# A change to a kernel

A Trainium2 kernel in raw Bass. Each change is traced through the code before it is run; then its result is given, and at the end why.

## The inputs

The reference program's inputs, by name, type and shape:

~~~text
L0_attn_x: float32 [16, 256, 128]
L0_attn_x_r: float32 [1, 1, 128]
L0_attn_x_w: float32 [1, 1, 128]
L0_attn_x_k: float32 [1, 1, 128]
L0_attn_x_v: float32 [1, 1, 128]
L0_attn_x_a: float32 [1, 1, 128]
L0_attn_x_g: float32 [1, 1, 128]
L0_attn_W_r: float32 [128, 128]
L0_attn_W_w: float32 [128, 128]
L0_attn_W_k: float32 [128, 128]
L0_attn_W_v: float32 [128, 128]
L0_attn_W_a: float32 [128, 128]
L0_attn_W_g: float32 [128, 128]
L0_attn_W_out: float32 [128, 128]
L0_attn_b_out: float32 [128]
L0_attn_gn_w: float32 [128]
L0_attn_gn_b: float32 [128]
L0_ffn_Wg: float32 [4, 128, 4]
L0_ffn_bg: float32 [4, 4]
L0_ffn_W1: float32 [4, 128, 512]
L0_ffn_b1: float32 [4, 512]
L0_ffn_W2: float32 [4, 512, 128]
L0_ffn_b2: float32 [4, 128]
~~~

## The kernel

This version passes the check below.

~~~python
import numpy as np
import concourse.bass as bass
from concourse import mybir
from contextlib import ExitStack
D = 128
SEQS, LEN = 16, 256
TOK = SEQS * LEN
E, F, R = 4, 512, 4
FT = F // D
BLK = 512
NB = TOK // BLK
TPB = BLK // D
RP = 32
RT = BLK // RP
TURNS = R * NB
STEPS = TURNS * E
PASSES = TURNS // 2
GRP, GW = 16, 8
LN_EPS = 1e-5
GN_EPS = 0.00064
RSQRT_SEED = float(0x5F3759DF)
WARM_UP = 40
SPLIT_PASSES = 3
TAIL_PASS = PASSES - 3
DMA = 16
SPLITS = 5
MIX_FROM, MIX_EVERY = 15, 7
QUADS = 4
def batch_of(k):
    return k if k < NB else NB + (k - NB) // QUADS
WG_AT = (QUADS - 1) * RP
P_R, P_W, P_K, P_V, P_A, P_G = range(6)
assert PASSES == SEQS and BLK == 2 * LEN
def mixer_gated_experts(nc, x, proj_t, mixes, wout_t, chan_vecs, wg, bg, w1, b1, w2, b2, cw_scratch, out):
    f32 = mybir.dt.float32
    f32r = mybir.dt.float32r
    i32 = mybir.dt.int32
    ALU = mybir.AluOpType
    ACT = mybir.ActivationFunctionType
    AX = mybir.AxisListType
    with ExitStack() as ctx:
        def sb(name, shape, dt=f32):
            return ctx.enter_context(nc.sbuf_tensor(name, shape, dt))
        def bank(name):
            return ctx.enter_context(nc.psum_tensor(name, [128, 512], f32))
        def sem(name):
            return ctx.enter_context(nc.semaphore(name))
        xn_t = sb("xn_t", [128, SEQS, LEN + 1])
        cur = sb("cur", [128, TOK])
        w1_hi, w1_lo = sb("w1_hi", [128, E, F], f32r), sb("w1_lo", [128, E, F], f32r)
        w2_hi, w2_lo = sb("w2_hi", [128, E * FT, D], f32r), sb("w2_lo", [128, E * FT, D], f32r)
        pj_hi, pj_lo = sb("pj_hi", [128, 6, D], f32r), sb("pj_lo", [128, 6, D], f32r)
        wo_hi, wo_lo = sb("wo_hi", [128, D], f32r), sb("wo_lo", [128, D], f32r)
        wg_c = sb("wg_c", [128, R, E])
        wg_hl = sb("wg_hl", [128, R, 2 * E], f32r)
        wg_pad = sb("wg_pad", [128, WG_AT + 128], f32r)
        b1_c = sb("b1_c", [128, E * FT])
        b2_c = sb("b2_c", [128, E])
        bg_b = sb("bg_b", [128, R * E])
        vec = sb("vec", [128, 3])
        gnw4, gnb2 = sb("gnw4", [128, 1]), sb("gnb2", [128, 1])
        mix = sb("mix", [128, 6])
        ident = sb("ident", [128, 128])
        cur_hi, cur_lo = sb("cur_hi", [128, SPLITS, BLK], f32r), sb("cur_lo", [128, SPLITS, BLK], f32r)
        g = sb("g", [128, 2, FT * BLK])
        g_hi, g_lo = sb("g_hi", [128, 2, FT * BLK], f32r), sb("g_lo", [128, 2, FT * BLK], f32r)
        tmp = sb("tmp", [128, 2, BLK])
        cw_b = sb("cw_b", [128, 2, BLK * E])
        lgt = sb("lgt", [128, RT, RP])
        lg = sb("lg", [128, RT * E])
        ahead = sb("ahead", [128, RT, E, E])
        rank = sb("rank", [128, RT * E])
        half_sel = sb("half_sel", [128, RT * E])
        sel_l = sb("sel_l", [128, RT * E])
        sel_sum = sb("sel_sum", [128, RT])
        lg_d = sb("lg_d", [128, RT * E])
        lg_th = sb("lg_th", [128, RT * E])
        cw_e = sb("cw_e", [128, E, RP])
        cw = sb("cw", [128, 2, E * RP])
        xx = sb("xx", [128, LEN])
        xm = sb("xm", [128, 2, LEN])
        xm_hi, xm_lo = sb("xm_hi", [128, 2, 2, LEN], f32r), sb("xm_lo", [128, 2, 2, LEN], f32r)
        rw, ag, kv = sb("rw", [128, 2, LEN]), sb("ag", [128, 2, LEN]), sb("kv", [128, 2, LEN])
        uk, u, dec = sb("uk", [128, LEN]), sb("u", [128, LEN]), sb("dec", [128, LEN])
        st = sb("st", [128, LEN])
        mixed = st
        gsum, gvar = sb("gsum", [128, 2 * GRP]), sb("gvar", [128, 2 * GRP])
        cen, sq = sb("cen", [128, 2 * D]), sb("sq", [128, 2 * D])
        y0, y1, yt = sb("y0", [128, 2 * GRP]), sb("y1", [128, 2 * GRP]), sb("yt", [128, 2 * GRP])
        rt, mn = sb("rt", [128, 2 * GRP]), sb("mn", [128, 2 * D])
        gn = sb("gn", [128, LEN])
        gated = gn
        go_hi, go_lo = sb("go_hi", [128, LEN], f32r), sb("go_lo", [128, LEN], f32r)
        stats = sb("stats", [128, 2 * TPB, 6])
        mean, mdif, veps, rstd = (sb(n, [128, 2 * TPB]) for n in ("mean", "mdif", "veps", "rstd"))
        th, o, xr = (sb(n, [128, 2, BLK]) for n in ("th", "o", "xr"))
        z = th
        xn_st = o
        w1_raw = g[:, 0, :].rearrange("p (e f) -> p e f", e=E)
        w2_raw = g[:, 1, :].rearrange("p (t h) -> p t h", h=D)
        proj_raw = cw_b[:, 1, 0:6 * D].rearrange("p (k j) -> p k j", k=6)
        wo_raw = cw_b[:, 1, 6 * D:7 * D]
        hb = [bank(f"h_bank{i}") for i in range(FT)]
        yb = [bank(f"y_bank{i}") for i in range(2)]
        rb = bank("r_bank")
        pb = bank("p_bank")
        x_loaded = [sem(f"x_loaded{c}") for c in range(NB)]
        w1_loaded = [sem(f"w1_loaded{e}") for e in range(E)]
        w2_loaded, mixw_loaded = sem("w2_loaded"), sem("mixw_loaded")
        gate_loaded, small_loaded = sem("gate_loaded"), sem("small_loaded")
        wg_split, gates_padded = sem("wg_split"), sem("gates_padded")
        made = sem("made")
        hi_split = sem("hi_split")
        lo_split = sem("lo_split")
        rstd_ready = sem("rstd_ready")
        xn_ready = sem("xn_ready")
        edge_zeroed, summed = sem("edge_zeroed"), sem("summed")
        cur_split = sem("cur_split")
        up_done = sem("up_done")
        gelu_done = sem("gelu_done")
        g_hi_done = sem("g_hi_done")
        g_lo_done = sem("g_lo_done")
        down_done = sem("down_done")
        combined = sem("combined")
        r_full, r_empty = sem("r_full"), sem("r_empty")
        p_full, p_empty = sem("p_full"), sem("p_empty")
        lgd_ready, lgth_ready = sem("lgd_ready"), sem("lgth_ready")
        cw_ready, cw_saved = sem("cw_ready"), sem("cw_saved")
        cwb_ready = [sem(f"cwb_ready{q}") for q in range(2)]
        xm_ready = sem("xm_ready")
        m_ready, mn_ready, go_ready = sem("m_ready"), sem("mn_ready"), sem("go_ready")
        dve_step = sem("dve_step")
        th_ready, z_ready = sem("th_ready"), sem("z_ready")
        x_again = [sem(f"x_again{q}") for q in range(2)]
        stored = [sem(f"stored{q}") for q in range(2)]
        def as_f32(ap):
            return ap.bitcast(f32)
        def norm_scale(engine, off, tiles):
            for c in tiles:
                h, t = c // TPB, c % TPB
                ins = engine.tensor_scalar(xn_st[:, h, t * D:(t + 1) * D], cur[:, off + c * D:off + (c + 1) * D],
                                           mean[:, c:c + 1], rstd[:, c:c + 1], ALU.subtract, ALU.mult)
                if t == TPB - 1:
                    ins.then_inc(xn_ready, 1)
        GATEW, SMALL, MIXW = 2, 4, 2
        J_RW, J_AG, J_KV, J_MIXED, J_MN, J_S = range(6)
        JOBS = 6
        def norming(i):
            return i < SPLIT_PASSES
        def ending(i):
            return i >= TAIL_PASS
        def routed(i):
            return SPLIT_PASSES <= i <= TAIL_PASS and i % 2 == 1
        def kinds_of(i):
            kinds = []
            if i < SPLIT_PASSES:
                kinds += ["logits_odd", "norm_even", "logits_even", "norm_odd"]
            if i == SPLIT_PASSES:
                kinds += ["logits_odd"]
            if ending(i):
                kinds += ["end_even"]
            if routed(i):
                kinds += ["logits_four"]
            if ending(i):
                kinds += ["end_odd"]
            if i == PASSES - 1:
                kinds += ["end_6"]
            return kinds
        R_BEFORE = 3
        r_jobs = {}
        for i in range(PASSES):
            for name in kinds_of(i):
                r_jobs[i, name] = R_BEFORE + len(r_jobs)
        r_jobs[PASSES - 1, "end_7"] = R_BEFORE + len(r_jobs)
        def end_job(b):
            i = TAIL_PASS + b // 2
            if i < PASSES:
                return r_jobs[i, "end_odd" if b % 2 else "end_even"]
            return r_jobs[PASSES - 1, f"end_{b}"]
        def mixers_at(s):
            return [(m, s - MIX_FROM - MIX_EVERY * m) for m in range(SEQS) if 0 <= s - MIX_FROM - MIX_EVERY * m < 8]
        def splits_at(i, t):
            if norming(i):
                return {3: (2 * i + 2,), 7: (2 * i + 3,)}.get(t, ())
            if i == SPLIT_PASSES:
                return {1: (2 * i + 2, 2 * i + 3), 3: (2 * i + 4, 2 * i + 5)}.get(t, ())
            if i <= TAIL_PASS:
                return {1: (2 * i + 4,), 3: (2 * i + 5,)}.get(t, ())
            return ()
        block = ctx.enter_context(nc.Block())
        @block.sync
        def _(sp):
            def load_x(c):
                sp.dma_start(cur[:, c * BLK:(c + 1) * BLK].rearrange("p (t d) -> p t d", t=TPB),
                             x[c * BLK:(c + 1) * BLK, :].rearrange("(t p) d -> p t d", p=128)).then_inc(x_loaded[c], DMA)
            load_x(0)
            load_x(1)
            for e in range(E):
                sp.dma_start(w1_raw[:, e, :], w1[e]).then_inc(w1_loaded[e], DMA)
            sp.dma_start(w2_raw, w2.rearrange("e (t p) h -> p (e t) h", p=128)).then_inc(w2_loaded, DMA)
            sp.dma_start(b1_c[:, :], b1).then_inc(small_loaded, DMA)
            sp.dma_start(vec[:, :], chan_vecs).then_inc(small_loaded, DMA)
            sp.dma_start(mix[:, :], mixes).then_inc(small_loaded, DMA)
            sp.dma_start(b2_c[:, :], b2).then_inc(small_loaded, DMA)
            sp.dma_start(wo_raw, wout_t).then_inc(mixw_loaded, DMA)
            sp.dma_start(proj_raw, proj_t.rearrange("d (k j) -> d k j", k=6)).then_inc(mixw_loaded, DMA)
            for c in range(2, NB):
                load_x(c)
            def spread_gates(k):
                q, n = k % 2, batch_of(k)
                row = RP * (k % QUADS if k >= NB else 0)
                sp.wait_ge(cw_ready, n + 1)
                if k >= 2:
                    sp.wait_ge(combined, 2 + E * (k - 1))
                sp.dma_start(cw_scratch[q].rearrange("p c -> (p c)").rearrange("(e t c) -> t e c", e=E, t=RT),
                             cw[row:row + RT, n % 2, :].rearrange("t (e c) -> t e c", e=E)).then_inc(cw_saved, DMA)
                sp.wait_ge(cw_saved, DMA * (k + 1))
                sp.dma_start(cw_b[:, q, :],
                             cw_scratch[q].rearrange("p c -> (p c)").partition_broadcast(128)).then_inc(cwb_ready[q], DMA)
            def load_x_again(b):
                if b >= 2:
                    sp.wait_ge(r_empty, end_job(b - 2) + 1)
                sp.dma_start(xr[:, b % 2, :].rearrange("p (t d) -> p t d", t=TPB),
                             x[b * BLK:(b + 1) * BLK, :].rearrange("(t p) d -> p t d", p=128)).then_inc(x_again[b % 2], DMA)
            def store(b):
                sp.wait_ge(r_empty, end_job(b) + 1)
                sp.dma_start(out[b * BLK:(b + 1) * BLK, :].rearrange("(t p) d -> p t d", p=128),
                             o[:, b % 2, :].rearrange("p (t d) -> p t d", t=TPB)).then_inc(stored[b % 2], DMA)
            spread_gates(0)
            for i in range(TAIL_PASS):
                spread_gates(2 * i + 1)
                spread_gates(2 * i + 2)
            for i in range(TAIL_PASS, PASSES):
                b = 2 * (i - TAIL_PASS)
                load_x_again(b)
                load_x_again(b + 1)
                spread_gates(2 * i + 1)
                store(b)
                if i < PASSES - 1:
                    spread_gates(2 * i + 2)
                else:
                    load_x_again(NB - 2)
                store(b + 1)
            load_x_again(NB - 1)
            store(NB - 2)
            store(NB - 1)
            for q in range(2):
                sp.wait_ge(stored[q], DMA * (NB // 2))
        @block.gpsimd
        def _(pool):
            pool.memset(ident[:, :], 0.0).then_inc(made, 1)
            pool.memset(ahead[:, :, :, :], 0.0).then_inc(made, 1)
            pool.wait_ge(made, 2)
            pool.affine_select(out=ident[:, :], in_=ident[:, :], compare_op=ALU.not_equal, fill=1.0,
                               base=0, pattern=[[-1, 128]], channel_multiplier=1).then_inc(made, 1)
            pool.memset(cw_e[:, :, :], 0.0).then_inc(gates_padded, 1)
            pool.memset(xn_t[:, :, 0:1], 0.0).then_inc(edge_zeroed, 1)
            for e in range(E):
                pool.wait_ge(hi_split, e + 1)
                nc.gpsimd.tensor_tensor(w1_lo[:, e, :], w1_raw[:, e, :], as_f32(w1_hi[:, e, :]),
                                        ALU.subtract).then_inc(lo_split, 1)
            for e in range(E):
                h = slice(e * FT, (e + 1) * FT)
                pool.wait_ge(hi_split, E + e + 1)
                nc.gpsimd.tensor_tensor(w2_lo[:, h, :], w2_raw[:, h, :], as_f32(w2_hi[:, h, :]),
                                        ALU.subtract).then_inc(lo_split, 1)
            pool.wait_ge(hi_split, 2 * E + 2)
            nc.gpsimd.tensor_tensor(wo_lo[:, :], wo_raw, as_f32(wo_hi[:, :]), ALU.subtract).then_inc(lo_split, 1)
            nc.gpsimd.tensor_tensor(pj_lo[:, :, :], proj_raw, as_f32(pj_hi[:, :, :]), ALU.subtract).then_inc(lo_split, 1)
            for i in range(PASSES):
                for t in range(8):
                    s = 8 * i + t
                    if norming(i) and (1 if i > 0 else 3) <= t <= 4:
                        pool.wait_ge(rstd_ready, i + 2)
                        if t >= 3:
                            pool.wait_ge(xn_ready, 2 * i + 3)
                        norm_scale(nc.gpsimd, (i + 1) * (2 * BLK), (2 * t - 2, 2 * t - 1))
                    pool.wait_ge(combined, s + 3)
                    if s > 0:
                        pool.wait_ge(summed, DMA * s)
                    pool.dma_start(cur[:, s // E % NB * BLK:(s // E % NB + 1) * BLK], tmp[:, t % 2, :],
                                   accum_op=ALU.add).then_inc(summed, DMA)
        @block.scalar
        def _(act):
            act.dma_start(wg_c[:, :, :], wg.rearrange("d (r e) -> d r e", r=R)).then_inc(gate_loaded, DMA)
            act.dma_start(bg_b[:, :], bg.partition_broadcast(128)).then_inc(gate_loaded, DMA)
            act.wait_ge(made, 3)
            nc.scalar.activation(th[:, 0, 0:1], ident[:, 0:1], ACT.Gelu_apprx_tanh)
            for e in range(E):
                act.wait_ge(w1_loaded[e], DMA)
                nc.scalar.activation(w1_hi[:, e, :], w1_raw[:, e, :], ACT.Copy).then_inc(hi_split, 1)
            def router_tanh(k):
                n, p = batch_of(k), slice(0, RP if k < NB else QUADS * RP)
                act.wait_ge(lgd_ready, n + 1)
                nc.scalar.activation(lg_th[p, :], lg_d[p, :], ACT.Tanh).then_inc(lgth_ready, 1)
            def hidden(s1, e, gb, between=None):
                if s1 == 0:
                    act.wait_ge(lo_split, E)
                else:
                    act.wait_ge(down_done, s1)
                for half in range(2):
                    for ft in (2 * half, 2 * half + 1):
                        act.wait_ge(up_done, 4 * s1 + ft + 1)
                        nc.scalar.activation(g[:, gb, ft * BLK:(ft + 1) * BLK], hb[ft][:, :], ACT.Gelu_apprx_tanh,
                                             bias=b1_c[:, e * FT + ft:e * FT + ft + 1]).then_inc(gelu_done, 1)
                    act.wait_ge(gelu_done, 4 * s1 + 2 * half + 2)
                    h = slice(half * FT * BLK // 2, (half + 1) * FT * BLK // 2)
                    nc.scalar.activation(g_hi[:, gb, h], g[:, gb, h], ACT.Copy).then_inc(g_hi_done, 1)
                    if half == 0 and between is not None:
                        between()
            def take_rw(m):
                act.wait_ge(p_full, JOBS * m + J_RW + 1)
                nc.scalar.activation(rw[:, :, :], pb[:, :].rearrange("p (a t) -> p a t", a=2), ACT.Tanh,
                                     scale=0.5).then_inc(p_empty, 1)
            def take_ag(m):
                act.wait_ge(p_full, JOBS * m + J_AG + 1)
                nc.scalar.activation(ag[:, :, :], pb[:, :].rearrange("p (a t) -> p a t", a=2), ACT.Tanh,
                                     scale=0.5).then_inc(p_empty, 1)
            def take_kv(m):
                act.wait_ge(p_full, JOBS * m + J_KV + 1)
                nc.scalar.activation(kv[:, 0, :], pb[:, 0:LEN], ACT.Tanh)
                nc.scalar.activation(kv[:, 1, :], pb[:, LEN:2 * LEN], ACT.Copy).then_inc(p_empty, 1)
            def take_s(m):
                act.wait_ge(p_full, JOBS * m + J_S + 1)
                nc.scalar.activation(xn_t[:, m, 1:LEN + 1], pb[:, 0:LEN],
                                     ACT.Identity, bias=vec[:, 2:3]).then_inc(p_empty, 1)
            TAKES = {1: take_rw, 2: take_ag, 3: take_kv, 7: take_s}
            def one_pass(i):
                between = {}
                if i <= SPLIT_PASSES:
                    between[2] = lambda: router_tanh(2 * i + 1)
                if norming(i) or routed(i):
                    between[6] = lambda: router_tanh(2 * i + 2)
                if ending(i):
                    b = 2 * (i - TAIL_PASS)
                    between[0] = lambda: end_tanh(b)
                    between[4] = lambda: end_tanh(b + 1)
                if i == PASSES - 1:
                    between[6] = lambda: end_tanh(NB - 2)
                for t in range(8):
                    for m, stage in mixers_at(8 * i + t):
                        if stage in TAKES:
                            TAKES[stage](m)
                    if 8 * i + t + 1 < STEPS:
                        hidden(8 * i + t + 1, (t + 1) % 4, (t + 1) % 2, between.get(t))
            def end_tanh(b):
                act.wait_ge(summed, DMA * (STEPS - E * (NB - b - 1)))
                if b >= 2:
                    act.wait_ge(r_full, end_job(b - 2) + 1)
                nc.scalar.activation(th[:, b % 2, :], cur[:, b * BLK:(b + 1) * BLK], ACT.Tanh,
                                     scale=0.5).then_inc(th_ready, 1)
            act.wait_ge(w2_loaded, DMA)
            for e in range(E):
                h = slice(e * FT, (e + 1) * FT)
                nc.scalar.activation(w2_hi[:, h, :], w2_raw[:, h, :], ACT.Copy).then_inc(hi_split, 1)
            act.wait_ge(mixw_loaded, DMA * MIXW)
            nc.scalar.activation(wo_hi[:, :], wo_raw, ACT.Copy).then_inc(hi_split, 1)
            nc.scalar.activation(pj_hi[:, :, :], proj_raw, ACT.Copy).then_inc(hi_split, 1)
            router_tanh(0)
            act.wait_ge(small_loaded, DMA * SMALL)
            hidden(0, 0, 0)
            act.wait_ge(lo_split, 2 * E)
            for i in range(PASSES):
                one_pass(i)
            end_tanh(NB - 1)
        @block.vector
        def _(dve):
            class Own:
                n = 0
            def link(ins):
                Own.n += 1
                ins.then_inc(dve_step, 1)
                dve.wait_ge(dve_step, Own.n)
            def inverse_root(v, n, out):
                a, b, t = y0[:, 0:n], y1[:, 0:n], yt[:, 0:n]
                link(nc.vector.tensor_scalar(a.bitcast(i32), v.bitcast(i32), -0.5, RSQRT_SEED, ALU.mult, ALU.add))
                for target in (b, a, out):
                    link(nc.vector.tensor_tensor(t, a, a, ALU.mult))
                    link(nc.vector.scalar_tensor_tensor(out=t, in0=t, scalar=-0.5, in1=v, op0=ALU.mult, op1=ALU.mult))
                    last = nc.vector.scalar_tensor_tensor(out=target, in0=t, scalar=1.5, in1=a, op0=ALU.add, op1=ALU.mult)
                    if target is not out:
                        link(last)
                    a = target
                return last
            def norm_stats(off, loaded=None):
                for t in range(2 * TPB):
                    if loaded is not None and t % TPB == 0:
                        dve.wait_ge(loaded[t // TPB], DMA)
                    last = nc.vector.bn_stats(stats[:, t, :], cur[:, off + t * D:off + (t + 1) * D])
                link(last)
                mean_a, sq_a, mean_b, sq_b = (stats[:, :, n] for n in (1, 2, 4, 5))
                nc.vector.tensor_tensor(mean[:, :], mean_a, mean_b, ALU.add)
                link(nc.vector.tensor_tensor(mdif[:, :], mean_a, mean_b, ALU.subtract))
                nc.vector.tensor_scalar(mean[:, :], mean[:, :], 0.5, None, ALU.mult)
                nc.vector.tensor_tensor(veps[:, :], sq_a, sq_b, ALU.add)
                link(nc.vector.tensor_tensor(mdif[:, :], mdif[:, :], mdif[:, :], ALU.mult))
                link(nc.vector.tensor_scalar(veps[:, :], veps[:, :], 1.0 / D, LN_EPS, ALU.mult, ALU.add))
                link(nc.vector.scalar_tensor_tensor(out=veps[:, :], in0=mdif[:, :], scalar=0.25, in1=veps[:, :],
                                                    op0=ALU.mult, op1=ALU.add))
            def norm_root():
                inverse_root(veps[:, :], 2 * TPB, rstd[:, :]).then_inc(rstd_ready, 1)
            def store_block(seq, off, job):
                dve.wait_ge(r_full, job + 1)
                dve.wait_ge(edge_zeroed, 1)
                xb = xn_t[:, seq:seq + 2, 1:LEN + 1]
                nc.vector.tensor_scalar(xb, rb[:, :].rearrange("p (b t) -> p b t", b=2), 1.0, None,
                                        ALU.mult).then_inc(r_empty, 1)
                dve.wait_ge(r_empty, job + 1)
                link(nc.vector.tensor_scalar(cur[:, off:off + BLK].rearrange("p (b t) -> p b t", b=2), xb, 1.0, None,
                                             ALU.mult))
            def split_cur(k):
                off, q = k % NB * BLK, k % SPLITS
                if k >= NB:
                    dve.wait_ge(summed, DMA * E * (k - NB + 1))
                if k >= SPLITS:
                    dve.wait_ge(up_done, E * FT * (k - SPLITS + 1))
                if k == 0 or k % NB == QUADS - 1 and k > NB:
                    nc.vector.tensor_scalar(wg_pad[:, WG_AT:WG_AT + 2 * E], as_f32(wg_hl[:, k // NB, :]), 1.0, None,
                                            ALU.mult)
                nc.vector.tensor_scalar(cur_hi[:, q, :], cur[:, off:off + BLK], 1.0, None, ALU.mult).then_inc(cur_split, 1)
                dve.wait_ge(cur_split, 2 * k + 1)
                nc.vector.tensor_tensor(cur_lo[:, q, :], cur[:, off:off + BLK], as_f32(cur_hi[:, q, :]),
                                        ALU.subtract).then_inc(cur_split, 1)
            def router_scores(k, job):
                n, p, rnd = batch_of(k), slice(0, RP if k < NB else QUADS * RP), k // NB
                rows = p.stop
                l3 = lg[p, :].rearrange("p (t e) -> p t e", e=E)
                bg3 = bg_b[p, rnd * E:(rnd + 1) * E].unsqueeze(1).to_broadcast([rows, RT, E])
                dve.wait_ge(r_full, job + 1)
                nc.vector.transpose(lgt[p, :, :].rearrange("p t c -> p (t c)"), rb[p, :]).then_inc(r_empty, 1)
                dve.wait_ge(r_empty, job + 1)
                link(nc.vector.tensor_tensor(l3, lgt[p, :, 0:E], lgt[p, :, E:2 * E], ALU.add))
                link(nc.vector.tensor_tensor(l3, l3, bg3, ALU.add))
                for e in range(E):
                    if e > 0:
                        last = nc.vector.tensor_tensor(ahead[p, :, e, 0:e], l3[:, :, 0:e],
                                                       l3[:, :, e:e + 1].to_broadcast([rows, RT, e]), ALU.is_ge)
                    if e < E - 1:
                        nc.vector.tensor_tensor(ahead[p, :, e, e + 1:E], l3[:, :, e + 1:E],
                                                l3[:, :, e:e + 1].to_broadcast([rows, RT, E - 1 - e]), ALU.is_gt)
                link(last)
                link(nc.vector.tensor_reduce(rank[p, :], ahead[p, :, :, :].rearrange("p t a b -> p (t a) b"), AX.X, ALU.add))
                nc.vector.tensor_scalar(half_sel[p, :], rank[p, :], 1.5, 0.5, ALU.is_lt, ALU.mult)
                link(nc.vector.scalar_tensor_tensor(out=sel_l[p, :], in0=rank[p, :], scalar=1.5, in1=lg[p, :],
                                                    op0=ALU.is_lt, op1=ALU.mult))
                link(nc.vector.tensor_reduce(sel_sum[p, :], sel_l[p, :].rearrange("p (t e) -> p t e", e=E), AX.X, ALU.add))
                nc.vector.scalar_tensor_tensor(out=lg_d[p, :].rearrange("p (t e) -> p t e", e=E),
                                               in0=sel_sum[p, :].unsqueeze(2).to_broadcast([rows, RT, E]), scalar=-0.5,
                                               in1=l3, op0=ALU.mult, op1=ALU.add).then_inc(lgd_ready, 1)
            def router_gates(k):
                n, p = batch_of(k), slice(0, RP if k < NB else QUADS * RP)
                dve.wait_ge(lgth_ready, n + 1)
                link(nc.vector.scalar_tensor_tensor(out=cw_e[p, :, 0:RT].rearrange("p e t -> p t e"),
                                                    in0=lg_th[p, :].rearrange("p (t e) -> p t e", e=E), scalar=1.0,
                                                    in1=half_sel[p, :].rearrange("p (t e) -> p t e", e=E),
                                                    op0=ALU.add, op1=ALU.mult))
                if n >= 2:
                    dve.wait_ge(cw_saved, DMA * (n - 1 if n < NB + 2 else NB + QUADS * (n - 1 - NB)))
                nc.vector.transpose(cw[p, n % 2, :], cw_e[p, :, :].rearrange("p e t -> p (e t)")).then_inc(cw_ready, 1)
            def g_low_part(s1, gb):
                for half in range(2):
                    dve.wait_ge(g_hi_done, 2 * s1 + half + 1)
                    h = slice(half * FT * BLK // 2, (half + 1) * FT * BLK // 2)
                    nc.vector.tensor_tensor(g_lo[:, gb, h], g[:, gb, h], as_f32(g_hi[:, gb, h]),
                                            ALU.subtract).then_inc(g_lo_done, 1)
            def combine(i, t):
                s, q, e = 8 * i + t, t // 4, t % 4
                dve.wait_ge(down_done, s + 2)
                if e == 0:
                    dve.wait_ge(cwb_ready[q], DMA * (i + 1))
                if s >= 2:
                    dve.wait_ge(summed, DMA * (s - 1))
                nc.vector.scalar_tensor_tensor(out=tmp[:, t % 2, :], in0=yb[t % 2][:, :], scalar=b2_c[:, e:e + 1],
                                               in1=cw_b[:, q, e * BLK:(e + 1) * BLK],
                                               op0=ALU.add, op1=ALU.mult).then_inc(combined, 1)
            norm_stats(0, x_loaded)
            norm_root()
            dve.wait_ge(rstd_ready, 1)
            norm_scale(nc.vector, 0, range(2 * TPB))
            dve.wait_ge(gate_loaded, DMA * GATEW)
            nc.vector.tensor_scalar(wg_hl[:, :, 0:E], wg_c[:, :, :], 1.0, None, ALU.mult).then_inc(wg_split, 1)
            dve.wait_ge(wg_split, 1)
            nc.vector.tensor_tensor(wg_hl[:, :, E:2 * E], wg_c[:, :, :], as_f32(wg_hl[:, :, 0:E]),
                                    ALU.subtract).then_inc(wg_split, 1)
            dve.wait_ge(wg_split, 2)
            dve.wait_ge(r_full, 1)
            nc.vector.tensor_scalar(cur[:, 0:BLK], rb[:, :], 1.0, None, ALU.mult).then_inc(r_empty, 1)
            dve.wait_ge(r_empty, 1)
            split_cur(0)
            dve.wait_ge(edge_zeroed, 1)
            nc.vector.tensor_scalar(xn_t[:, 0:2, 1:LEN + 1], cur[:, 0:BLK].rearrange("p (b t) -> p b t", b=2), 1.0,
                                    None, ALU.mult)
            dve.wait_ge(made, 3)
            router_scores(0, 1)
            dve.wait_ge(gates_padded, 1)
            router_gates(0)
            dve.wait_ge(small_loaded, DMA * SMALL)
            nc.vector.tensor_scalar(gnw4[:, :], vec[:, 0:1], 0.25, None, ALU.mult)
            nc.vector.tensor_scalar(gnb2[:, :], vec[:, 1:2], 0.5, None, ALU.mult).then_inc(combined, 2)
            g_low_part(0, 0)
            store_block(2, BLK, 2)
            split_cur(1)
            for off, width in ((0, WG_AT), (WG_AT + 2 * E, 128 - 2 * E)):
                nc.vector.tensor_scalar(wg_pad[:, off:off + width], ident[:, 0:width], 0.0, None, ALU.mult)
            for c in range(2, NB):
                dve.wait_ge(x_loaded[c], DMA)
            def mixer_input(i, job, kinds):
                xs = xn_t[:, i, :]
                if job == 0:
                    link(nc.vector.tensor_tensor(xx[:, :], xs[:, 0:LEN], xs[:, 1:LEN + 1], ALU.subtract))
                else:
                    dve.wait_ge(xm_ready, 6 * i + 2 * job)
                for n, k in enumerate(kinds):
                    last = nc.vector.scalar_tensor_tensor(out=xm[:, n, :], in0=xx[:, :], scalar=mix[:, k:k + 1],
                                                          in1=xs[:, 1:LEN + 1], op0=ALU.mult, op1=ALU.add)
                link(last)
                b = job % 2
                if job == 2:
                    dve.wait_ge(p_full, JOBS * i + J_RW + 1)
                nc.vector.tensor_scalar(xm_hi[:, b, :, :], xm[:, :, :], 1.0, None, ALU.mult).then_inc(xm_ready, 1)
                dve.wait_ge(xm_ready, 6 * i + 2 * job + 1)
                nc.vector.tensor_tensor(xm_lo[:, b, :, :], xm[:, :, :], as_f32(xm_hi[:, b, :, :]),
                                        ALU.subtract).then_inc(xm_ready, 1)
            def mixer_scan(i):
                dve.wait_ge(p_empty, JOBS * i + J_KV + 1)
                nc.vector.tensor_scalar(dec[:, :], rw[:, 1, :], -0.5, 0.5, ALU.mult, ALU.add)
                link(nc.vector.scalar_tensor_tensor(out=uk[:, :], in0=ag[:, 0, :], scalar=1.0, in1=kv[:, 0, :],
                                                    op0=ALU.add, op1=ALU.mult))
                link(nc.vector.scalar_tensor_tensor(out=u[:, :], in0=uk[:, :], scalar=0.5, in1=kv[:, 1, :],
                                                    op0=ALU.mult, op1=ALU.mult))
                link(nc.vector.tensor_tensor_scan(st[:, :], dec[:, :], u[:, :], 0.0, ALU.mult, ALU.add))
                nc.vector.scalar_tensor_tensor(out=mixed[:, :], in0=rw[:, 0, :], scalar=1.0, in1=st[:, :],
                                               op0=ALU.add, op1=ALU.mult).then_inc(m_ready, 1)
            def mixer_norm(i):
                dve.wait_ge(p_full, JOBS * i + J_MIXED + 1)
                m3 = pb[:, 0:2 * D].rearrange("p (g c) -> p g c", c=GW)
                link(nc.vector.tensor_reduce(gsum[:, :], m3, AX.X, ALU.add))
                nc.vector.scalar_tensor_tensor(out=cen[:, :].rearrange("p (g c) -> p g c", c=GW),
                                               in0=gsum[:, :].unsqueeze(2).to_broadcast([128, 2 * GRP, GW]),
                                               scalar=-1.0 / GW, in1=m3, op0=ALU.mult, op1=ALU.add).then_inc(p_empty, 1)
                dve.wait_ge(p_empty, JOBS * i + J_MIXED + 1)
                link(nc.vector.tensor_tensor(sq[:, :], cen[:, :], cen[:, :], ALU.mult))
                link(nc.vector.tensor_reduce(gvar[:, :], sq[:, :].rearrange("p (g c) -> p g c", c=GW), AX.X, ALU.add))
                link(nc.vector.tensor_scalar(gvar[:, :], gvar[:, :], 1.0 / (4 * GW), GN_EPS, ALU.mult, ALU.add))
                link(inverse_root(gvar[:, :], 2 * GRP, rt[:, :]))
                nc.vector.tensor_tensor(mn[:, :].rearrange("p (g c) -> p g c", c=GW),
                                        cen[:, :].rearrange("p (g c) -> p g c", c=GW),
                                        rt[:, :].unsqueeze(2).to_broadcast([128, 2 * GRP, GW]),
                                        ALU.mult).then_inc(mn_ready, 1)
            def mixer_gate(i):
                dve.wait_ge(p_full, JOBS * i + J_MN + 1)
                nc.vector.tensor_scalar(gn[:, :], pb[:, 0:LEN], gnw4[:, :], gnb2[:, :], ALU.mult,
                                        ALU.add).then_inc(p_empty, 1)
                dve.wait_ge(p_empty, JOBS * i + J_MN + 1)
                link(nc.vector.scalar_tensor_tensor(out=gated[:, :], in0=ag[:, 1, :], scalar=1.0, in1=gn[:, :],
                                                    op0=ALU.add, op1=ALU.mult))
                nc.vector.tensor_scalar(go_hi[:, :], gated[:, :], 1.0, None, ALU.mult).then_inc(go_ready, 1)
                dve.wait_ge(go_ready, 2 * i + 1)
                nc.vector.tensor_tensor(go_lo[:, :], gated[:, :], as_f32(go_hi[:, :]), ALU.subtract).then_inc(go_ready, 1)
            def end_product(b):
                q = b % 2
                dve.wait_ge(th_ready, b + 1)
                link(nc.vector.scalar_tensor_tensor(out=th[:, q, :], in0=th[:, q, :], scalar=1.0,
                                                    in1=cur[:, b * BLK:(b + 1) * BLK], op0=ALU.add, op1=ALU.mult))
                nc.vector.scalar_tensor_tensor(out=z[:, q, :].rearrange("p (b t) -> p b t", b=2),
                                               in0=th[:, q, :].rearrange("p (b t) -> p b t", b=2), scalar=0.5,
                                               in1=xn_t[:, 2 * b:2 * b + 2, 1:LEN + 1], op0=ALU.mult,
                                               op1=ALU.mult).then_inc(z_ready, 1)
            def end_output(b, job):
                q = b % 2
                dve.wait_ge(r_full, job + 1)
                dve.wait_ge(x_again[q], DMA * (b // 2 + 1))
                if b >= 2:
                    dve.wait_ge(stored[q], DMA * (b // 2))
                nc.vector.tensor_tensor(o[:, q, :], rb[:, :], xr[:, q, :], ALU.add).then_inc(r_empty, 1)
            def one_pass(i):
                b = 2 * (i - TAIL_PASS)
                for t in range(8):
                    s = 8 * i + t
                    for m, stage in mixers_at(s):
                        if stage == 0:
                            mixer_input(m, 0, (P_R, P_W))
                        elif stage == 1:
                            mixer_input(m, 1, (P_A, P_G))
                        elif stage == 2:
                            mixer_input(m, 2, (P_K, P_V))
                        elif stage == 3:
                            mixer_scan(m)
                        elif stage == 4:
                            mixer_norm(m)
                        elif stage == 6:
                            mixer_gate(m)
                    if t == 0:
                        if i == 0:
                            norm_stats(2 * BLK)
                        elif norming(i):
                            norm_root()
                    elif t == 1:
                        if ending(i):
                            end_product(b)
                    elif t == 2:
                        if i == 0:
                            norm_root()
                            dve.wait_ge(rstd_ready, 2)
                            norm_scale(nc.vector, 2 * BLK, range(TPB))
                    elif t == 3:
                        if ending(i):
                            end_output(b, r_jobs[i, "end_even"])
                        if norming(i):
                            store_block(4 * i + 4, i * (2 * BLK) + 2 * BLK, r_jobs[i, "norm_even"])
                    elif t == 5:
                        if ending(i):
                            end_product(b + 1)
                    elif t == 6:
                        if i + 1 < SPLIT_PASSES:
                            dve.wait_ge(xn_ready, 2 * i + 4)
                            norm_stats((i + 2) * (2 * BLK))
                    elif t == 7:
                        if norming(i):
                            store_block(4 * i + 6, i * (2 * BLK) + 3 * BLK, r_jobs[i, "norm_odd"])
                        if ending(i):
                            end_output(b + 1, r_jobs[i, "end_odd"])
                        if i == PASSES - 1:
                            end_product(NB - 2)
                    for k in splits_at(i, t):
                        split_cur(k)
                    if s + 1 < STEPS:
                        g_low_part(s + 1, (t + 1) % 2)
                    if t == 1 and i <= SPLIT_PASSES:
                        router_scores(2 * i + 1, r_jobs[i, "logits_odd"])
                    elif t == 2 and i <= SPLIT_PASSES:
                        router_gates(2 * i + 1)
                    elif t == 5 and norming(i):
                        router_scores(2 * i + 2, r_jobs[i, "logits_even"])
                    elif t == 5 and routed(i):
                        router_scores(2 * i + 2, r_jobs[i, "logits_four"])
                    elif t == 6 and (norming(i) or routed(i)):
                        router_gates(2 * i + 2)
                    combine(i, t)
            for i in range(PASSES):
                one_pass(i)
            end_output(NB - 2, end_job(NB - 2))
            dve.wait_ge(p_empty, JOBS * PASSES)
            end_product(NB - 1)
            end_output(NB - 1, end_job(NB - 1))
        @block.tensor
        def _(pe):
            def mm3(out_ap, w_hi, w_lo, v_hi, v_lo, start=True, stop=True):
                nc.tensor.matmul(out_ap, w_hi, v_lo, start=start, stop=False)
                nc.tensor.matmul(out_ap, w_lo, v_hi, start=False, stop=False)
                return nc.tensor.matmul(out_ap, w_hi, v_hi, start=False, stop=stop)
            def turn(job, src, tiles, ready, count, first=False):
                pe.wait_ge(ready, count)
                if not first:
                    pe.wait_ge(r_empty, job)
                for t in range(tiles):
                    ins = nc.tensor.transpose(rb[:, t * D:(t + 1) * D], src[:, t * D:(t + 1) * D], ident[:, :])
                    if first and t == 0:
                        ins.then_inc(down_done, 1)
                ins.then_inc(r_full, 1)
            def turn_mixer(i, job, src, ready):
                pe.wait_ge(ready, i + 1)
                pe.wait_ge(p_empty, JOBS * i + job)
                for t in range(2):
                    ins = nc.tensor.transpose(pb[:, t * D:(t + 1) * D], src[:, t * D:(t + 1) * D], ident[:, :])
                ins.then_inc(p_full, 1)
            def up(s1, e, q, split):
                first = s1 == 0
                if split is not None:
                    pe.wait_ge(cur_split, split)
                for ft in range(FT):
                    if not first:
                        pe.wait_ge(gelu_done, 4 * s1 + ft - 3)
                    w = slice(ft * D, (ft + 1) * D)
                    mm3(hb[ft][:, :], w1_hi[:, e, w], w1_lo[:, e, w], cur_hi[:, q, :], cur_lo[:, q, :]).then_inc(up_done, 1)
            def down(s, e, b):
                pe.wait_ge(combined, s + 1)
                for ft in range(FT):
                    if ft % 2 == 0:
                        pe.wait_ge(g_hi_done, 2 * s + ft // 2 + 1)
                    hi = g_hi[:, b, ft * BLK:(ft + 1) * BLK]
                    nc.tensor.matmul(yb[b][:, :], w2_hi[:, e * FT + ft, :], hi, start=(ft == 0), stop=False)
                    nc.tensor.matmul(yb[b][:, :], w2_lo[:, e * FT + ft, :], hi, start=False, stop=False)
                for ft in range(FT):
                    if ft % 2 == 0:
                        pe.wait_ge(g_lo_done, 2 * s + ft // 2 + 1)
                    last = nc.tensor.matmul(yb[b][:, :], w2_hi[:, e * FT + ft, :], g_lo[:, b, ft * BLK:(ft + 1) * BLK],
                                            start=False, stop=(ft == FT - 1))
                last.then_inc(down_done, 1)
            def logits_one(k, job):
                pe.wait_ge(cur_split, 2 * (k + 1))
                pe.wait_ge(r_empty, job)
                w = wg_pad[:, WG_AT:WG_AT + 2 * E]
                nc.tensor.matmul(rb[0:2 * E, :], w, cur_lo[:, k % SPLITS, :], start=True, stop=False)
                nc.tensor.matmul(rb[0:2 * E, :], w, cur_hi[:, k % SPLITS, :], start=False, stop=True).then_inc(r_full, 1)
            def logits_four(k, job):
                pe.wait_ge(r_empty, job)
                for n in range(QUADS):
                    pe.wait_ge(cur_split, 2 * (k + n + 1))
                    w = wg_pad[:, WG_AT - RP * n:WG_AT - RP * n + 128]
                    q = (k + n) % SPLITS
                    nc.tensor.matmul(rb[:, :], w, cur_lo[:, q, :], start=(n == 0), stop=False)
                    last = nc.tensor.matmul(rb[:, :], w, cur_hi[:, q, :], start=False, stop=(n == QUADS - 1))
                last.then_inc(r_full, 1)
            def project(i, job, kinds):
                pe.wait_ge(xm_ready, 6 * i + 2 * job + 2)
                if i + job > 0:
                    pe.wait_ge(p_empty, JOBS * i + job)
                for n, k in enumerate(kinds):
                    last = mm3(pb[:, n * LEN:(n + 1) * LEN], pj_hi[:, k, :], pj_lo[:, k, :],
                               xm_hi[:, job % 2, n, :], xm_lo[:, job % 2, n, :])
                last.then_inc(p_full, 1)
            def one_pass(i):
                b = 2 * (i - TAIL_PASS)
                for t in range(8):
                    s1 = 8 * i + t + 1
                    if s1 < STEPS:
                        k = s1 // E
                        up(s1, s1 % E, k % SPLITS, 2 * (k + 1) if s1 % E == 0 else None)
                    if norming(i) and t == 3:
                        turn(r_jobs[i, "norm_even"], xn_st[:, 0, :], TPB, xn_ready, 2 * i + 3)
                    if norming(i) and t == 7:
                        turn(r_jobs[i, "norm_odd"], xn_st[:, 1, :], TPB, xn_ready, 2 * i + 4)
                    down(8 * i + t, t % 4, t % 2)
                    if t == 0 and i <= SPLIT_PASSES:
                        logits_one(2 * i + 1, r_jobs[i, "logits_odd"])
                    elif t == 4 and norming(i):
                        logits_one(2 * i + 2, r_jobs[i, "logits_even"])
                    elif t == 4 and routed(i):
                        logits_four(2 * i + 2, r_jobs[i, "logits_four"])
                    for m, stage in mixers_at(8 * i + t):
                        if stage == 0:
                            project(m, 0, (P_R, P_W))
                        elif stage == 1:
                            project(m, 1, (P_A, P_G))
                        elif stage == 2:
                            project(m, 2, (P_K, P_V))
                        elif stage == 3:
                            turn_mixer(m, J_MIXED, mixed, m_ready)
                        elif stage == 5:
                            turn_mixer(m, J_MN, mn, mn_ready)
                        elif stage == 6:
                            pe.wait_ge(go_ready, 2 * m + 2)
                            pe.wait_ge(p_empty, JOBS * m + J_S)
                            mm3(pb[:, 0:LEN], wo_hi[:, :], wo_lo[:, :], go_hi[:, :], go_lo[:, :]).then_inc(p_full, 1)
                    if t == 2 and ending(i):
                        turn(r_jobs[i, "end_even"], z[:, 0, :], TPB, z_ready, b + 1)
                    elif t == 6 and ending(i):
                        turn(r_jobs[i, "end_odd"], z[:, 1, :], TPB, z_ready, b + 2)
                    elif t == 7 and i == PASSES - 1:
                        turn(r_jobs[i, "end_6"], z[:, 0, :], TPB, z_ready, NB - 1)
            pe.wait_ge(made, 3)
            for _ in range(WARM_UP):
                nc.tensor.transpose(pb[:, 0:D], ident[:, :], ident[:, :])
            turn(0, xn_st[:, 0, :], TPB, xn_ready, 1, first=True)
            logits_one(0, 1)
            pe.wait_ge(lo_split, 1)
            up(0, 0, 0, 2)
            turn(2, xn_st[:, 1, :], TPB, xn_ready, 2)
            pe.wait_ge(lo_split, 2 * E + 2)
            for i in range(PASSES):
                one_pass(i)
            turn(end_job(NB - 1), z[:, 1, :], TPB, z_ready, NB)
def kernel(**inputs):
    import concourse.bacc as _bacc
    from concourse.bass_utils import run_bass_kernel_spmd as _run
    a = {k: np.asarray(v) for k, v in inputs.items()}
    kinds = "rwkvag"
    host = {
        "x": a["L0_attn_x"].reshape(TOK, D),
        "proj_t": np.concatenate([a[f"L0_attn_W_{k}"].T for k in kinds], axis=1),
        "mixes": np.stack([a[f"L0_attn_x_{k}"].reshape(D) for k in kinds], axis=1),
        "wout_t": a["L0_attn_W_out"].T,
        "chan_vecs": np.stack([a["L0_attn_gn_w"], a["L0_attn_gn_b"], a["L0_attn_b_out"]], axis=1),
        "wg": a["L0_ffn_Wg"].transpose(1, 0, 2).reshape(D, R * E),
        "bg": a["L0_ffn_bg"].reshape(R * E),
        "w1": a["L0_ffn_W1"],
        "b1": a["L0_ffn_b1"].reshape(E * FT, D).T,
        "w2": a["L0_ffn_W2"],
        "b2": a["L0_ffn_b2"].T,
    }
    nc = _bacc.Bacc("TRN2", target_bir_lowering=False, num_devices=1)
    arrays, args = {}, []
    for name, v in host.items():
        v = np.ascontiguousarray(v)
        arrays[f"in_{name}"] = v
        args.append(nc.dram_tensor(f"in_{name}", v.shape, mybir.dt.from_np(v.dtype), kind="ExternalInput").ap())
    scratch = nc.dram_tensor("cw_scratch", (2, RP, RT * E), mybir.dt.float32, kind="Internal").ap()
    out = nc.dram_tensor("out_0", (TOK, D), mybir.dt.float32, kind="ExternalOutput").ap()
    mixer_gated_experts(nc, *args, scratch, out)
    r = _run(nc, [arrays], core_ids=[0])
    return r.results[0]["out_0"].reshape(SEQS, LEN, D)
~~~

## The check

Each version is built for the chip and then run in the instruction-level simulator with its race detector on. The run must end, and the outputs must be finite and agree with the reference within bounds. A version can fail by a data race, a semaphore race, a deadlock, NaN or inf, wrong values, a read of memory that it has not written, or a refusal by the build. The simulator fills memory that was never written with NaN and refuses most reads of bytes that still belong to an earlier tile. The race detector takes semaphore waits and drains, with what follows from them, as order. Queue order serves between TensorE's matmuls and transposes, except in the row-tile case below; on another engine it does not order a compute instruction's write after an earlier compute instruction's read, whatever the distance. It also counts as data races, when nothing orders them, two engines on one PSUM bank and 32-partition quadrant, reads included; two matmuls from different row tiles of one tiling mode into one bank and quadrant; and two Pool instructions in which different Q7 cores both read or both write the same 16 partitions, the cores being counted from each operand's start partition. A wait on an engine's compute instruction covers its earlier compute instructions. Most reads of SBUF or PSUM bytes last written under another tensor's name are refused, padding included.

## Change 1, to the kernel above

~~~diff
--- before.py
+++ after.py
@@ -115,7 +115,7 @@
         rstd_ready = sem("rstd_ready")
         xn_ready = sem("xn_ready")
         edge_zeroed, summed = sem("edge_zeroed"), sem("summed")
-        cur_split = sem("cur_split")
+        cur_split, cur_highs = sem("cur_split"), sem("cur_highs")
         up_done = sem("up_done")
         gelu_done = sem("gelu_done")
         g_hi_done = sem("g_hi_done")
@@ -327,6 +327,10 @@
             TAKES = {1: take_rw, 2: take_ag, 3: take_kv, 7: take_s}
             def one_pass(i):
                 between = {}
+                for t in range(8):
+                    highs = [k for k in splits_at(i, t) if k >= NB]
+                    if highs:
+                        between[t] = lambda highs=highs: [cur_high(k) for k in highs]
                 if i <= SPLIT_PASSES:
                     between[2] = lambda: router_tanh(2 * i + 1)
                 if norming(i) or routed(i):
@@ -343,6 +347,11 @@
                             TAKES[stage](m)
                     if 8 * i + t + 1 < STEPS:
                         hidden(8 * i + t + 1, (t + 1) % 4, (t + 1) % 2, between.get(t))
+            def cur_high(k):
+                off, q = k % NB * BLK, k % SPLITS
+                act.wait_ge(summed, DMA * E * (k - NB + 1))
+                act.wait_ge(up_done, E * FT * (k - SPLITS + 1))
+                nc.scalar.activation(cur_hi[:, q, :], cur[:, off:off + BLK], ACT.Copy).then_inc(cur_highs, 1)
             def end_tanh(b):
                 act.wait_ge(summed, DMA * (STEPS - E * (NB - b - 1)))
                 if b >= 2:
@@ -417,10 +426,15 @@
                 if k == 0 or k % NB == QUADS - 1 and k > NB:
                     nc.vector.tensor_scalar(wg_pad[:, WG_AT:WG_AT + 2 * E], as_f32(wg_hl[:, k // NB, :]), 1.0, None,
                                             ALU.mult)
-                nc.vector.tensor_scalar(cur_hi[:, q, :], cur[:, off:off + BLK], 1.0, None, ALU.mult).then_inc(cur_split, 1)
-                dve.wait_ge(cur_split, 2 * k + 1)
+                if k < NB:
+                    nc.vector.tensor_scalar(cur_hi[:, q, :], cur[:, off:off + BLK], 1.0, None,
+                                            ALU.mult).then_inc(cur_split, 1)
+                if k < NB:
+                    dve.wait_ge(cur_split, 2 * k + 1)
+                else:
+                    dve.wait_ge(cur_highs, k - NB + 1)
                 nc.vector.tensor_tensor(cur_lo[:, q, :], cur[:, off:off + BLK], as_f32(cur_hi[:, q, :]),
-                                        ALU.subtract).then_inc(cur_split, 1)
+                                        ALU.subtract).then_inc(cur_split, 1 if k < NB else 2)
             def router_scores(k, job):
                 n, p, rnd = batch_of(k), slice(0, RP if k < NB else QUADS * RP), k // NB
                 rows = p.stop
@@ -623,9 +637,13 @@
                         if i == PASSES - 1:
                             end_product(NB - 2)
                     for k in splits_at(i, t):
-                        split_cur(k)
+                        if k < NB:
+                            split_cur(k)
                     if s + 1 < STEPS:
                         g_low_part(s + 1, (t + 1) % 2)
+                    for k in splits_at(i, t):
+                        if k >= NB:
+                            split_cur(k)
                     if t == 1 and i <= SPLIT_PASSES:
                         router_scores(2 * i + 1, r_jobs[i, "logits_odd"])
                     elif t == 2 and i <= SPLIT_PASSES:
~~~

### Trace

1. The diff, in order.
 - Semaphores: `cur_highs` is added.
 - ScalarE `one_pass`: `between[t]` gets a lambda running `cur_high(k)` for each k >= 8 in `splits_at(i, t)`.
 - ScalarE `cur_high`: reads `cur`, writes `cur_hi[:, q, :]`, waits on `summed` and `up_done`, increments `cur_highs`.
 - VectorE `split_cur`: for k >= 8 the high copy goes, the wait becomes `cur_highs`, and the low subtraction adds 2 to `cur_split`.
 - VectorE `one_pass`: `split_cur(k)` for k >= 8 moves from before `g_low_part(s + 1, ...)` to after it. `wg_pad`, written inside `split_cur`, moves with it.

2. Are the `between` slots overwritten? With NB = 8, the k >= 8 entries are pass 3 t=1: (8, 9), t=3: (10, 11); pass 4: 12 at t=1, 13 at t=3; and so on to pass 13: 30 and 31. All lie at t = 1 or 3. The later assignments use 0, 2, 4 and 6, so none collides. `highs=highs` binds each list. `hidden` runs at every one of those steps, the greatest s1 being 108 < 128. All 24 high copies are issued, in k order.

3. Are the counts right? `cur_highs` reaches k - 7 after copy k, and `split_cur` waits for `k - NB + 1`, the same number: 1 for k=8, 24 for k=31. `cur_split` is 16 after k=7, then 18 after k=8, and 64 after k=31. `up` and `logits_four` wait for 2(k+1), which matches. A compute increment of 2 already occurs in `then_inc(combined, 2)`. Only ScalarE increments `cur_highs`, one instruction at a time.

4. Is the new ScalarE access ordered?
 - It reads `cur` after `summed` >= 64(k-7): 64 for k=8 (steps 0 to 3), 1536 for k=31 (steps 0 to 95). Pool's accumulating DMAs are serialised by their own `summed` wait, so that count means landed data. The next DMA into that block is step 4k, behind `up(4k)`, which waits for the low part, which waits for `cur_highs`.
 - It overwrites ring slot k % 5 after `up_done` >= 16(k-4): k=8 needs 64, k=11 needs 112, steps 0 to 27. VectorE's old read of that `cur_hi` slot precedes its `cur_split` increment, hence the earlier `up` and the `up_done` wait.
 - Earlier router matmuls on the slot precede the counted `up` in TensorE order; the Trainium skill's TensorE page says matmuls start and complete in program order.
 An ACTIVATE Copy to an f32r SBUF tile is the form used for `w1_hi`. These accesses are closed.

5. Can it deadlock? At k=11, `cur_high` runs inside `hidden(28)`, after half 0 has waited for `up_done` 114, beyond 112. Its `summed` need is 256, steps 0 to 15, whose combines preceded it on VectorE long before. VectorE then does `g_low_part(28)` and afterwards waits for `cur_highs` 4; the ScalarE half that `g_low_part` needs does not depend on that split. TensorE first needs k=8 at pass 3 t=7, after its split at t=1. No cycle appears.

6. Moved write of `wg_pad`: `if k == 0 or k % NB == QUADS - 1 and k > NB:` fires at k = 11, 19 and 27, all at t=3 of passes 3, 7 and 11. It writes columns 96 to 103 with the next round's gate weights. The windows `WG_AT - RP * n` to +128 are 96..224, 64..192, 32..160 and 0..128, and all contain 96..103.

7. What orders that write before the reads in pass 3? The n=0 matmuls wait for `cur_split` >= 18, met when k=8 finishes at t=1. n=1 needs 20 and n=2 needs 22. k=10 raises the count to 22 before `split_cur(11)` writes `wg_pad`. Only n=3, needing 24, is covered. The first three must rest on something else.

8. Other TensorE waits before `logits_four(8)`, which stands after `down(28, ...)`:
 - `down(28)` waits for `combined` >= 29, reached by `combine` of step 26, at t=2, before the write.
 - `down(28)` waits for `g_lo_done` >= 58, incremented by `g_low_part(28)` at step 27. Before the change, `split_cur(11)` stood ahead of `g_low_part(28)`, so this wait covered the write. Now `split_cur(11)` follows it, and the wait no longer does.
 - `up(29)` waits for `gelu_done`, raised by ScalarE, which waits on nothing VectorE did after the write.
 - `logits_four` waits for `r_empty` of the previous job, emptied by `router_scores(7)` at t=1.
 - Mixers at s=27: only m=1, stage 5, waiting for `mn_ready` from step 26. At s=28, TensorE handles mixers after `logits_four`.
 No wait remains that covers the write.

9. Could a reverse order hold, with the write always after the reads? No: VectorE waits only for `up_done` 112 and `cur_highs`, neither covering `logits_four(8)`. The write and the n = 0 to 2 stationary loads are concurrent. The same holds at k=19 (pass 7) and k=27 (pass 11). If the load ran first, round 0's gates would be used, but the missing order exists whatever the timing.

10. Does the old round's reading stay safe against the write? `logits_one(7)` at pass 3 t=0 precedes `up(27)`, covered by `up_done` 112. That direction closes.

11. Weighing: the ScalarE copy, counters and ring reuse hold. The fault is the moved `wg_pad` write, which lost the order it took from `g_lo_done`. It first appears in pass 3 between VectorE's write and TensorE's router matmuls, and a detector built on waits should report it before wrong values could matter. The forecast is a data race on `wg_pad`.

Verdict before the run: it fails with a data race (chance of passing: 5 in 100).

### Result

The version failed with a data race.

~~~text
RaceCondition: Single-core race (core 0)
READ(wg_pad) without proper synchronization with prior op WRITE(wg_pad) which is DVE instruction #440, but this READ is only synchronized with DVE instructions through #438.
Prior Instruction I-3498 : DVE TensorScalarPtr wait:S[up_done]>=112 out=[dt.float32r@wg_pad_set+96:[[224, 128], [1, 8]]] in=[dt.float32@wg_hl_set+8:[[32, 128], [1, 8]], 1] op0=AluOpType.mult reverse0=False op1=AluOpType.bypass reverse1=False apply_transpose=False is_tensor_scalar_addr=False is_scalar_tensor_tensor=False is_tensor_tensor_scan=False negate_second_output=False 
Current Instruction I-6719 :  PE Matmult wait:S[cur_split]>=18 out=[dt.float32@r_bank_set:[[512, 128], [1, 512]]] in=[dt.float32r@cur_lo_set+1536:[[2560, 128], [1, 512]], dt.float32r@wg_pad_set+96:[[224, 128], [1, 128]]] start_tensor_calc=True stop_tensor_calc=False tile_size=(128, 128) tile_position=(0, 0) 
~~~

## Trying a fix

Steps 6 to 8 found it: DVE #440 is the `wg_pad` write of k = 11 behind `up_done` 112, and `cur_split` 18 reaches only #438. A repair must hold every matmul of `logits_four` until the fourth split; that also covers k = 19 and 27.

~~~diff
--- before.py
+++ after.py
@@ -714,6 +714,6 @@
             def logits_four(k, job):
                 pe.wait_ge(r_empty, job)
+                pe.wait_ge(cur_split, 2 * (k + QUADS))
                 for n in range(QUADS):
-                    pe.wait_ge(cur_split, 2 * (k + n + 1))
                     w = wg_pad[:, WG_AT - RP * n:WG_AT - RP * n + 128]
                     q = (k + n) % SPLITS
~~~

The first router matmul now waits for `cur_split` 24, 40 or 56 in the three passes with a gate write, and the increment reaching that count follows the write on VectorE. No new cycle is likely: the n = 3 matmuls already needed this count, and the fourth split needs no result of `logits_four`. Instruction counts and space are unchanged. The remaining risk is a second fault in the moved ScalarE copies, hidden by this race; steps 4 and 5 argue against it. Chance of passing: 91 in 100.

The patched version passed the check.

The pass confirms that waiting for the fourth split before n = 0 cures the race, with the ScalarE copies kept and k = 19 and 27 covered; it was not run on a chip. Given up is starting n = 0 to 2 earlier, even where k = 12, 20 and 28 need no gate write. "`cur_split` 18 reaches only #438": `g_lo_done` 58 reaches #438. "must": restoring the write's place also serves. "Instruction counts" holds for the compute instructions; each `logits_four` has three fewer `wait_ge` calls.

## Why change 1 failed

By the check's rule a wait on an engine's compute instruction covers its compute instructions up to the counted increment, none after it. Before the change `wg_pad` was written ahead of `g_low_part(28)`, so `g_lo_done` 58, awaited in `down(28)`, protected the load. The patched wait counts a `cur_split` increment that follows the write instead.

A chip can be harmed too: the Trainium skill's page "Trainium Architecture — The Big Picture" says the engines synchronize only through semaphores, so n=0 could load round 0's gates (not run).

The trace in hindsight. Steps 7 and 8 decided it: `cur_split` leaves n = 0 to 2 uncovered, and `g_lo_done` 58 no longer includes the write.

Step 5 is false: "TensorE first needs k=8 at pass 3 t=7". `logits_four(8)` needs it at t=4 through `cur_split` 18, as step 7 itself says; no cycle follows either way.

Step 9 is false: "VectorE waits only for `up_done` 112 and `cur_highs`". `split_cur(11)` also waits for `summed` 256, which covers steps 0 to 15 and so not `logits_four(8)`.

The first run settles the race on `wg_pad` for pass 3. The patched version ran to the end with the new ScalarE copies and the writes at k=19 and k=27, so steps 3 to 5 hold in their conclusions on counts, access order and deadlock.

To carry over. When a helper call moves past another instruction on its engine, list every buffer the helper writes, side writes such as `wg_pad` included, and check whether a reader was covered only by a later instruction's semaphore that now comes first.
